# A change to a kernel

A Trainium2 kernel in Tile for eight cores. Each change is traced through the code before it is run; then its result is given, and at the end why.

## The inputs

From the reference program:

~~~python
kernel_name = 'mk_conv_attn_hybrid_d2_conv_nhwc96_b0d37e'
~~~

The reference program's inputs, by name, type and shape, before any split over the cores:

~~~text
x: bfloat16 [4, 64, 64, 96]
L0_conv_ln_gamma: bfloat16 [96]
L0_conv_ln_beta: bfloat16 [96]
L0_conv_W_in: bfloat16 [96, 4896]
L0_conv_b_in: bfloat16 [4896]
L0_conv_W_out: bfloat16 [96, 96]
L0_conv_b_out: bfloat16 [96]
L1_attn_Wqkv: bfloat16 [96, 288]
L1_attn_bqkv: bfloat16 [288]
L1_attn_Wff: bfloat16 [96, 96]
L1_attn_bff: bfloat16 [96]
L1_ffn_W1: bfloat16 [384, 96]
L1_ffn_b1: bfloat16 [384]
L1_ffn_W2: bfloat16 [96, 384]
L1_ffn_b2: bfloat16 [96]
~~~

## The kernel

This version passes the check below.

~~~python
import numpy as np
import ml_dtypes
import concourse.bass as bass
from concourse import mybir
from concourse.libnrt import get_dma_mask_from_physical, logical_to_physical_core_id
from concourse.libnrt import PhysicalAddress
BF = mybir.dt.bfloat16
F32 = mybir.dt.float32
F16 = mybir.dt.float16
U16 = mybir.dt.uint16
AL = mybir.AluOpType
AF = mybir.ActivationFunctionType
ET = mybir.EngineType
LNEXP = "natural_log_exp_and_others"
NU = 24
C = 96
H = 48
T = 4096
CH = 512
NCH = T // CH
NG = 4
GRP = 512
MAGIC = float(3 * 2 ** 30)
def input_shard_spec():
    return {"x": (("core_a", "core_b"), None, None, None)}
def _tables():
    bf = np.zeros((128, 128 + 144 + 96 + 96 + 64 + 96 + 64 * 12), np.float32)
    off = {}
    pos = 0
    def put(name, arr):
        nonlocal pos
        off[name] = (pos, arr.shape[0], arr.shape[1])
        bf[: arr.shape[0], pos:pos + arr.shape[1]] = arr
        pos += arr.shape[1]
    put("ident", np.eye(128, dtype=np.float32))
    ind = np.zeros((128, 144), np.float32)
    for cg in range(3):
        for p in range(128):
            ind[p, cg * 48 + cg * 16 + p // 8] = 1.0
    put("ind", ind)
    j = -1.0 / 96.0
    jhi = float(np.float32(j).astype(ml_dtypes.bfloat16))
    put("jhi", np.full((96, 96), jhi, np.float32))
    put("jlo", np.full((96, 96), j - jhi, np.float32))
    oh = np.zeros((96, 64), np.float32)
    for k in range(8):
        oh[:, k * 8 + k] = 1.0
    put("oh", oh)
    hm = np.zeros((96, 96), np.float32)
    for h in range(6):
        hm[h * 16:(h + 1) * 16, h * 16:(h + 1) * 16] = 0.25
    put("hm", hm)
    sel = np.zeros((8, 8 * 96), np.float32)
    for k in range(8):
        sel[k, k * 96:(k + 1) * 96] = 1.0
    put("sel", sel)
    f = np.zeros((96, 288), np.float32)
    f[:, 0:96] = np.eye(96) - 1.0 / 96.0
    for c in range(96):
        g = c // 3
        f[g * 3:(g + 1) * 3, 96 + c] = 1.0 / 3.0
    f[:, 192:288] = np.eye(96)
    return bf.astype(ml_dtypes.bfloat16), off, f
def kernel(tc, ins, outs):
    nc = tc.nc
    out = outs[0]
    x = ins["x"]
    tab, off, ftab = _tables()
    tab_d = nc.inline_tensor(tab, name="tab_bf")
    ftab_d = nc.inline_tensor(ftab, name="tab_f32")
    one_d = (nc.inline_tensor(np.ones((1, T), ml_dtypes.bfloat16), name="one_bf"),
             nc.inline_tensor(np.ones((1, T), np.float16), name="one_hf"))
    W_in, b_in = ins["L0_conv_W_in"], ins["L0_conv_b_in"]
    with (
        tc.sbuf_pool(name="const", bufs=1) as cp,
        tc.sbuf_pool(name="work", bufs=2) as wp,
    ):
        yo = cp.tile([H, NG * GRP], BF, name="yo")
        s1o = cp.tile([C, C], BF, name="s1o")
        gath = cp.tile([128, 8, NG, 384], BF, name="gath")
        with tc.collective(
            replica_groups=[list(range(8))],
            shared_outs=[yo[:], s1o[:], gath[:]],
            sems=6 + NG,
        ) as cc, tc.manual_schedule():
            body(nc, tc, cc, ins, out, x, tab, off, tab_d, ftab_d, one_d, W_in, b_in,
                 cp, wp, yo, s1o, gath)
def peer(arm, rank):
    logical = arm.logical - arm.logical % 8 + rank
    phys = logical_to_physical_core_id(logical, arm.node_id_4)
    pa = PhysicalAddress.from_phys(phys, node_id=arm.node_id_4)
    return pa, get_dma_mask_from_physical(arm.pa.phys, phys)
def body(nc, tc, cc, ins, out, x, tab, off, tab_d, ftab_d, one_d, W_in, b_in,
         cp, wp, yo, s1o, gath):
    nc.scalar.preload_act_table_set(LNEXP)
    tabs = cp.tile([128, tab.shape[1]], BF, name="tabs")
    nc.sync.dma_start(out=tabs[:, 0:128], in_=tab_d[:, 0:128])
    xt = cp.tile([128, 8, 4, C], BF, name="xt")
    xv = x.rearrange("b h w c -> (b h w) c").rearrange("(m p j) c -> p m j c", p=128, j=4)
    for i, eng in enumerate((nc.scalar, nc.sync, nc.scalar, nc.sync)):
        eng.dma_start(out=xt[:, 2 * i:2 * i + 2], in_=xv[:, 2 * i:2 * i + 2])
    nc.scalar.dma_start(out=tabs[:, 128:], in_=tab_d[:, 128:])
    ftabs = cp.tile([C, 288], F32, name="ftabs")
    nc.gpsimd.dma_start(out=ftabs[:], in_=ftab_d[:, :])
    def K(name):
        o, r, n = off[name]
        return tabs[0:r, o:o + n]
    ident = K("ident")
    i96 = ident[0:C, 0:C]
    hb_sp = nc.sync.partition_id() % 2
    hb_pe = nc.tensor.partition_id() % 2
    NW = 3 * H + 3 * 768
    W = cp.tile([C + 1, NW], BF, name="W")
    b_in2 = b_in.rearrange("(o n) -> o n", o=1)
    big_in = W_in[:, 3 * C:].rearrange("c (k n) -> c k n", k=3)
    big_b = b_in2[:, 3 * C:].rearrange("c (k n) -> c k n", k=3)
    for base, dst in ((2 * C, 0), (0, H)):
        nc.sync.dma_start(out=W[0:C, dst:dst + H], in_=W_in[:, bass.ds(hb_sp * H + base, H)])
        nc.sync.dma_start(out=W[C:C + 1, dst:dst + H], in_=b_in2[:, bass.ds(hb_sp * H + base, H)])
    Wv = W[:, 3 * H:].rearrange("c (k n) -> c k n", k=3)
    nc.sync.dma_start(out=Wv[0:C], in_=big_in[:, :, bass.ds(hb_sp * 768, 768)])
    nc.sync.dma_start(out=Wv[C:C + 1], in_=big_b[:, :, bass.ds(hb_sp * 768, 768)])
    nc.sync.dma_start(out=W[0:C, 2 * H:3 * H], in_=W_in[:, bass.ds(hb_sp * H + C, H)])
    nc.sync.dma_start(out=W[C:C + 1, 2 * H:3 * H], in_=b_in2[:, bass.ds(hb_sp * H + C, H)])
    AO, BO, CO = 3 * H, 3 * H + 768, 3 * H + 1536
    xT = cp.tile([C + 1, T], BF, name="xT")
    xn = cp.tile([C + 1, T], F16, name="xn")
    ua = cp.tile([C + 1, NG * GRP], BF, name="ua")
    nc.gpsimd.dma_start(out=xT[C:C + 1, :], in_=one_d[0][:, :])
    nc.gpsimd.dma_start(out=xn[C:C + 1, :], in_=one_d[1][:, :])
    gam8 = cp.tile([8, C], BF, name="gam8")
    nc.gpsimd.dma_start(out=gam8[:], in_=ins["L0_conv_ln_gamma"].rearrange("(o n) -> o n", o=1).to_broadcast([8, C]))
    betab = cp.tile([C, 1], BF, name="betab")
    nc.gpsimd.dma_start(out=betab[:], in_=ins["L0_conv_ln_beta"].rearrange("(n o) -> n o", o=1))
    w1 = cp.tile([128, 3, C], BF, name="w1")
    nc.gpsimd.dma_start(out=w1[:], in_=ins["L1_ffn_W1"].rearrange("(b p) c -> p b c", p=128))
    w2 = cp.tile([C, 384], BF, name="w2")
    nc.gpsimd.dma_start(out=w2[:], in_=ins["L1_ffn_W2"][:, :])
    b1 = cp.tile([128, 3, 1], BF, name="b1")
    nc.gpsimd.dma_start(out=b1[:], in_=ins["L1_ffn_b1"].rearrange("(b p o) -> p b o", p=128, o=1))
    b2 = cp.tile([128, C], BF, name="b2")
    nc.gpsimd.dma_start(out=b2[:], in_=ins["L1_ffn_b2"].rearrange("(o n) -> o n", o=1).to_broadcast([128, C]))
    Ib = cp.tile([C + 1, C], BF, name="Ib")
    nc.gpsimd.dma_start(out=Ib[0:C, :], in_=tab_d[0:C, 0:C])
    nc.gpsimd.dma_start(out=Ib[C:C + 1, :], in_=ins["L0_conv_b_out"].rearrange("(o n) -> o n", o=1))
    Wqkv = cp.tile([C + 1, 288], BF, name="Wqkv")
    nc.gpsimd.dma_start(out=Wqkv[0:C, :], in_=ins["L1_attn_Wqkv"][:, :])
    nc.gpsimd.dma_start(out=Wqkv[C:C + 1, :], in_=ins["L1_attn_bqkv"].rearrange("(o n) -> o n", o=1))
    Wff = cp.tile([C, C], BF, name="Wff")
    nc.gpsimd.dma_start(out=Wff[:], in_=ins["L1_attn_Wff"][:, :])
    bff = cp.tile([1, C], BF, name="bff")
    nc.gpsimd.dma_start(out=bff[:], in_=ins["L1_attn_bff"].rearrange("(o n) -> o n", o=1))
    nc.gpsimd.dma_start(out=ua[C:C + 1, :], in_=one_d[0][:, 0:NG * GRP])
    Wo = cp.tile([H, 2, C], BF, name="Wo")
    nc.sync.dma_start(out=Wo[:, 0, :], in_=ins["L0_conv_W_out"][bass.ds(hb_sp * H, H), :])
    nc.sync.dma_start(out=Wo[:, 1, :], in_=ins["L0_conv_W_out"][bass.ds(H - hb_sp * H, H), :])
    eps = cp.tile([128, 2], F32, name="eps")
    nc.vector.memset(eps[:, 0:1], 1e-5)
    nc.vector.memset(eps[:, 1:2], 1e-3)
    ones = cp.tile([128, 512], BF, name="ones")
    nc.vector.memset(ones[:], 1.0)
    onef = cp.tile([1, C], F32, name="onef")
    nc.vector.memset(onef[:], 1.0)
    du = cp.tile([C, T + 1], F16, name="du")
    nc.vector.memset(du[:, 0:1], 0.0)
    gd = cp.tile([H, T], F16, name="gd")
    ysb = cp.tile([H, 2, NG * GRP], BF, name="ysb")
    tsb = cp.tile([C, NG * GRP], BF, name="tsb")
    M = cp.tile([C + 1, C], BF, name="M")
    W1T = cp.tile([C, 3, 128], F16, name="W1T")
    W2T = cp.tile([128, 3, C], F16, name="W2T")
    b1f = cp.tile([128, 3], F32, name="b1f")
    b2h = cp.tile([128, C], F16, name="b2h")
    WqT = cp.tile([C, C + 1], BF, name="WqT")
    s1 = cp.tile([C, C], BF, name="s1")
    n1 = cp.tile([C, C], BF, name="n1")
    e97 = cp.tile([1, C + 1], BF, name="e97")
    nc.vector.memset(e97[:], 0.0)
    nc.vector.memset(e97[:, C:C + 1], 1.0)
    def q_mul(ap16):
        u = ap16.bitcast(U16)
        nc.vector.tensor_scalar(u, u, MAGIC, MAGIC, AL.add, AL.subtract)
    def norm(src, dst, n, alloc, between):
        hold = {}
        def one():
            zc = alloc([C, n], "zc")
            nc.tensor.matmul(zc[:], i96, src, start=True, stop=False)
            nc.tensor.matmul(zc[:], K("jhi"), src, start=False, stop=False)
            nc.tensor.matmul(zc[:], K("jlo"), src, start=False, stop=True)
            hold["sq"] = sq = wp.tile([C, n], BF, name="sq2")
            nc.scalar.activation(sq[:], zc[:], AF.Square)
            hold["zs"] = zs = wp.tile([C, n], BF, name="zs")
            nc.vector.tensor_copy(zs[:], zc[:])
        def two():
            vs = alloc([1, n], "vv")
            nc.tensor.matmul(vs[:], ones[0:C, 0:1], hold["sq"][:], start=True, stop=True)
            lv = wp.tile([1, n], F32, name="lv2", bufs=1)
            nc.scalar.activation(lv[:], vs[:], AF.Ln, bias=eps[0:1, 0:1], scale=1.0 / 96.0)
            hold["rf"] = rf = wp.tile([1, n], F16, name="rf2")
            nc.scalar.activation(rf[:], lv[:], AF.Exp, scale=-0.5)
        def three():
            rb = alloc([C, n], "rb")
            nc.tensor.matmul(rb[:], oneh[0:1, 0:C], hold["rf"][:], start=True, stop=True)
            nc.vector.tensor_tensor(dst, hold["zs"][:], rb[:], AL.mult)
        return one, two, three
    oneh = cp.tile([1, C], F16, name="oneh")
    nc.vector.memset(oneh[:], 1.0)
    with (
        tc.psum_pool(name="psb", bufs=2) as psb,
        tc.psum_pool(name="psm", bufs=1) as psm,
    ):
        scan_phase(**{k: v for k, v in locals().items()})
    with tc.psum_pool(name="pst", bufs=1) as pst:
        tail_phase(**{k: v for k, v in locals().items() if k not in ("psb", "psm")})
def scan_phase(nc, tc, cc, ins, cp, wp, psb, psm, yo, s1o, xt, K, ident, i96, hb_pe, W, AO, BO, CO,
               gam8, betab, Wo, Ib, Wqkv, Wff, bff, w1, w2, b1, b2, eps, ones, xT, xn, ua, du, gd, ysb, tsb,
               M, W1T, W2T, b1f, b2h, WqT, s1, n1, e97, q_mul, norm, ftabs, **_):
    def big(shape, dt, name):
        return psb.tile(shape, dt, name=name, tag="big")
    def misc(shape, name, dt=F32):
        return psm.tile(shape, dt, name=name, tag="misc", bufs=2)
    def warm(n):
        p = misc([128, CH], "warm")
        for _ in range(n):
            nc.tensor.matmul(p[:], ones[:, 0:128], ones[:], start=True, stop=True)
    warm(7)
    bst = cp.tile([C, 8, 6], F32, name="bst")
    for m in range(8):
        tp = big([C, 4, 128], BF, "tp") if m % 2 else misc([C, 4, 128], "tp", BF)
        for j in range(4):
            nc.tensor.transpose(tp[:, j, :], xt[:, m, j, :], ident)
        nc.vector.bn_stats(bst[:, m, :], tp[:].rearrange("c j p -> c (j p)"))
        nc.scalar.copy(xT[0:C, m * CH:(m + 1) * CH].rearrange("c (p j) -> c j p", j=4), tp[:])
    warm(8)
    st = cp.tile([C, 8], F32, name="st")
    nc.vector.bn_aggr(st[:, 0:2], bst[:].rearrange("c a b -> c (a b)"))
    nc.vector.scalar_tensor_tensor(st[:, 1:2], st[:, 0:1], st[:, 0:1], st[:, 1:2], AL.mult, AL.add)
    gs = misc([C, 2], "gs")
    nc.tensor.matmul(gs[:], ftabs[:, 96:192], st[:, 0:2], start=True, stop=True)
    nc.vector.tensor_copy(st[:, 2:4], gs[:])
    nc.vector.scalar_tensor_tensor(st[:, 4:5], st[:, 2:3], st[:, 2:3], st[:, 3:4], AL.mult, AL.subtract)
    nc.scalar.activation(st[:, 5:6], st[:, 4:5], AF.Ln, bias=eps[0:C, 0:1], scale=-1.0)
    nc.scalar.activation(st[:, 6:7], st[:, 5:6], AF.Exp, scale=-0.5)
    W1 = cp.tile([C + 1, C], F16, name="Wcen")
    nc.vector.scalar_tensor_tensor(st[:, 7:8], st[:, 2:3], -1.0, st[:, 6:7], AL.mult, AL.mult)
    nc.vector.tensor_scalar(W1[0:C, :], ftabs[:, 0:96], st[:, 6:7], None, AL.mult)
    po = misc([1, C], "po")
    nc.tensor.matmul(po[:], st[:, 7:8], ftabs[:, 0:96], start=True, stop=True)
    nc.vector.tensor_copy(W1[C:C + 1, :], po[:])
    selg = cp.tile([8, 8, C], F16, name="selg")
    nc.gpsimd.tensor_tensor(selg[:], K("sel").rearrange("p (a b) -> p a b", a=8),
                            gam8[:, None, :].to_broadcast([8, 8, C]), AL.mult)
    betaf = cp.tile([C, 1], F32, name="betaf")
    nc.gpsimd.tensor_copy(betaf[:], betab[:])
    oh = K("oh").rearrange("p (a b) -> p a b", a=8)
    vs = psm.tile([8, CH], F32, name="vs", tag="kv", bufs=1)
    for i in range(4):
        zp = big([C, 2, CH], F32, "zp")
        for j in range(2):
            m = 2 * i + j
            nc.tensor.matmul(zp[:, j, :], W1[:], xT[:, m * CH:(m + 1) * CH], start=True, stop=True)
        sq = wp.tile([C, 2, CH], BF, name="sq")
        nc.scalar.activation(sq[:], zp[:], AF.Square)
        nc.vector.tensor_copy(xn[0:C, 2 * i * CH:2 * (i + 1) * CH].rearrange("c (a b) -> c a b", a=2), zp[:])
        for j in range(2):
            m = 2 * i + j
            nc.tensor.matmul(vs[:], oh[:, m, :], sq[:, j, :], start=(m == 0), stop=(m == 7))
    warm(6)
    lv = wp.tile([8, CH], F32, name="lv", bufs=1)
    nc.scalar.activation(lv[:], vs[:], AF.Ln, bias=eps[0:8, 1:2], scale=1.0 / 96.0)
    rf = wp.tile([8, CH], F16, name="rf", bufs=1)
    nc.scalar.activation(rf[:], lv[:], AF.Exp, scale=-0.5)
    w1h = cp.tile([128, 3, C], F16, name="w1h")
    w1b = cp.tile([128, 3, C], BF, name="w1b")
    w2h = cp.tile([C, 384], F16, name="w2h")
    w2b = cp.tile([C, 384], BF, name="w2b")
    b1h = cp.tile([128, 3], F16, name="b1h")
    for h_, o_ in ((w1h[:], w1[:]), (w2h[:], w2[:]), (b1h[:], b1[:, :, 0]), (b2h[:], b2[:])):
        nc.vector.tensor_copy(h_, o_)
    for h_ in (w1h, w2h, b1h, b2h):
        q_mul(h_[:])
    nc.vector.tensor_copy(w1b[:], w1h[:])
    nc.vector.tensor_copy(w2b[:], w2h[:])
    nc.vector.tensor_copy(b1f[:], b1h[:])
    def weights(b):
        tp = misc([C, 128], "tw1", BF)
        nc.tensor.transpose(tp[:], w1b[:, b, :], ident)
        nc.scalar.copy(W1T[:, b, :], tp[:])
        tp2 = misc([128, C], "tw2", BF)
        nc.tensor.transpose(tp2[:], w2b[:, b * 128:(b + 1) * 128], i96)
        nc.scalar.copy(W2T[:, b, :], tp2[:])
    def wq():
        tq = misc([C, C + 1], "tq", BF)
        nc.tensor.transpose(tq[:], Wqkv[:, 0:C], ident[0:C + 1, 0:C + 1])
        nc.scalar.copy(WqT[:], tq[:])
    def scale(m):
        sl = slice(m * CH, (m + 1) * CH)
        rb = misc([C, CH], "rb")
        nc.tensor.matmul(rb[:], selg[:, m, :], rf[:], start=True, stop=True)
        nc.vector.tensor_tensor(xn[0:C, sl], xn[0:C, sl], rb[:], AL.mult)
        eng = nc.vector if m == 0 else nc.gpsimd
        eng.tensor_scalar(xn[0:C, sl], xn[0:C, sl], 1.0, betaf[:], AL.mult, AL.add)
    def delta(m):
        sl = slice(m * CH, (m + 1) * CH)
        dup = misc([C, CH], "dup")
        nc.tensor.matmul(dup[:], W[:, 0:C], xn[:, sl], start=True, stop=True)
        nc.scalar.copy(du[:, m * CH + 1:(m + 1) * CH + 1], dup[:])
    def gate(m):
        sl = slice(m * CH, (m + 1) * CH)
        gp = misc([H, CH], "gp")
        nc.tensor.matmul(gp[:], W[:, C:C + H], xn[:, sl], start=True, stop=True)
        gsb = wp.tile([H, CH], F16, name="gsb")
        nc.scalar.activation(gsb[:], gp[:], AF.Sigmoid)
        nc.vector.tensor_tensor(gd[:, sl], gsb[:], du[0:H, m * CH + 1:(m + 1) * CH + 1], AL.mult)
    rows = {}
    def spread(m):
        c0 = m * CH
        dbc = wp.tile([128, 3, CH], F16, name="dbc")
        ubc = wp.tile([128, 3, CH], F16, name="ubc")
        for cg in range(3):
            nc.sync.dma_start(out=dbc[:, cg, :],
                              in_=du[cg * 16:(cg + 1) * 16, c0:c0 + CH].rearrange("(a o) t -> a o t", o=1).to_broadcast([16, 8, CH]))
            nc.sync.dma_start(out=ubc[:, cg, :],
                              in_=du[H + cg * 16:H + (cg + 1) * 16, c0 + 1:c0 + 1 + CH].rearrange("(a o) t -> a o t", o=1).to_broadcast([16, 8, CH]))
        rows[m] = dbc, ubc
    ind = K("ind").rearrange("p (a b) -> p a b", a=3)
    xTv = xT[:].rearrange("c (k h w) -> c k h w", h=2, w=256)
    a_s, b_s, c_s, ap_, bp_, g_, cg_, yp_ = ({} for _ in range(8))
    def proj(k):
        m, cg = divmod(k, 3)
        c0 = m * CH
        for base, name, dst, bufs in ((AO, "pa", a_s, 3), (BO, "pb", b_s, 3), (CO, "pc", c_s, 4)):
            p = big([128, 2, CH], F32, name)
            for sh in range(2):
                o = base + cg * 256 + sh
                nc.tensor.matmul(p[:, sh, :], W[:, o:o + 255:2], xn[:, c0:c0 + CH], start=True, stop=True)
            dst[k] = wp.tile([128, 2, CH], F16, name=name + "s", bufs=bufs)
            nc.scalar.copy(dst[k][:], p[:])
    def mul_a(k):
        m, cg = divmod(k, 3)
        ap_[k] = wp.tile([128, 2, CH], F16, name="ap_")
        nc.vector.tensor_tensor(ap_[k][:], a_s.pop(k)[:], rows[m][0][:, cg:cg + 1, :].to_broadcast([128, 2, CH]), AL.mult)
    def mul_b(k):
        m, cg = divmod(k, 3)
        bp_[k] = wp.tile([128, 2, CH], F16, name="bp_", bufs=3)
        nc.gpsimd.tensor_tensor(bp_[k][:], b_s.pop(k)[:], rows[m][1][:, cg:cg + 1, :].to_broadcast([128, 2, CH]), AL.mult)
    def scan(k, sh):
        if sh == 0:
            g_[k] = wp.tile([128, 2, CH], BF, name="g%d" % (k % 3))
        init = 0.0 if k < 3 else g_[k - 3][:, sh, CH - 1:CH]
        nc.vector.tensor_tensor_scan(g_[k][:, sh, :], ap_[k][:, sh, :], bp_[k][:, sh, :], init, AL.mult, AL.add)
    def mul_c(k):
        cg_[k] = wp.tile([128, 2, CH], BF, name="cgp", bufs=3)
        eng = nc.vector if k % 3 == 0 else nc.gpsimd
        eng.tensor_tensor(cg_[k][:], c_s.pop(k)[:], g_[k][:], AL.mult)
    def total(k):
        m, cg = divmod(k, 3)
        if cg == 0:
            yp_[m] = psm.tile([H, CH], F32, name="yp", tag="y", bufs=1)
        for sh in range(2):
            nc.tensor.matmul(yp_[m][:], ind[:, cg, :], cg_[k][:, sh, :],
                             start=(cg == 0 and sh == 0), stop=(cg == 2 and sh == 1))
    def finish(m):
        c0 = m * CH
        nc.vector.tensor_tensor(ysb[:, :, m * 256:(m + 1) * 256],
                                yp_[m][:].rearrange("c (h w) -> c h w", h=2),
                                gd[:, c0:c0 + CH].rearrange("c (h w) -> c h w", h=2), AL.mult)
    def send(idx, k0, k1):
        cs = slice(k0 * 256, k1 * 256)
        for arm in tc.SwitchCoreId([ET.Pool], n=128):
            r = arm.logical % 8
            pa, mask = peer(arm, r ^ 1)
            cc.remote_dma(yo[:, cs], ysb[:, 1 - r % 2, cs], remote_sem=cc.sems[idx],
                          pid=pa.pnc, routing_id=pa.rid, dma_engine_mask=mask)
    def arrive(idx, k0, k1):
        cs = slice(k0 * 256, k1 * 256)
        cc.wait_inc(cc.sems[idx], 16, acquire=[yo[:, cs]])
    kvp = [None]
    def post(k0, k1):
        n = (k1 - k0) * 256
        cs = slice(k0 * 256, k1 * 256)
        nt = n // 128
        hold = {}
        def first():
            tp = misc([C, n], "tps")
            nc.tensor.matmul(tp[:], Ib[:], xTv[:, k0:k1, bass.ds(hb_pe, 1), :], start=True, stop=False)
            nc.tensor.matmul(tp[:], Wo[:, 0, :], ysb[:, bass.ds(hb_pe, 1), cs], start=False, stop=False)
            nc.tensor.matmul(tp[:], Wo[:, 1, :], yo[:, cs], start=False, stop=True)
            nc.scalar.copy(tsb[:, cs], tp[:])
        def kv():
            kvs = hold["kvs"] = wp.tile([128, 4, 192], BF, name="kvs")
            for q in range(nt // 2):
                kvt = misc([128, 384], "kvt")
                for s in range(2):
                    o = k0 * 256 + (2 * q + s) * 128
                    nc.tensor.matmul(kvt[:, s * 192:(s + 1) * 192], ua[:, o:o + 128], Wqkv[:, C:3 * C],
                                     start=True, stop=True)
                nc.scalar.copy(kvs[:, 2 * q:2 * q + 2, :], kvt[:].rearrange("p (s e) -> p s e", s=2))
        def outer():
            if kvp[0] is None:
                kvp[0] = psm.tile([C, C], F32, name="kvp", tag="kv", bufs=1)
            kvs = hold["kvs"]
            for s in range(nt):
                nc.tensor.matmul(kvp[0][:], kvs[:, s, 96:192], kvs[:, s, 0:96],
                                 start=(k0 == 0 and s == 0), stop=(k1 == 8 and s == nt - 1))
        return [first, *norm(tsb[:, cs], ua[0:C, cs], n, misc, None), kv, outer]
    jobs = {}
    def at(slot, fn, *args):
        jobs.setdefault(slot, []).append((fn, args))
    for m in range(2, 8):
        at(m - 2, scale, m)
    for m in range(2, 8):
        at(m - 1, delta, m)
        at(3 * m - 3, spread, m)
    for m in range(8):
        at(m, gate, m)
    for b in range(3):
        at(8 + b, weights, b)
    at(11, wq)
    at(7, nc.scalar.preload_act_table_set, LNEXP)
    plan = [(0, 0, 2, 8), (1, 2, 4, 14), (2, 4, 6, 20), (3, 6, 7, 23), (4, 7, 8, 25)]
    for idx, k0, k1, s0 in plan:
        at(s0, send, idx, k0, k1)
        at(s0 + 1, arrive, idx, k0, k1)
        for i, fn in enumerate(post(k0, k1)):
            at(s0 + 2 + i, fn)
    scale(0)
    delta(0)
    spread(0)
    scale(1)
    delta(1)
    proj(0)
    proj(1)
    spread(1)
    mul_b(0)
    mul_a(0)
    last = max(jobs)
    for k in range(last + 1):
        if 0 <= k - 2 < NU:
            total(k - 2)
        if k + 2 < NU:
            proj(k + 2)
        if k < NU:
            scan(k, 0)
        if k + 1 < NU:
            mul_b(k + 1)
            mul_a(k + 1)
        if k < NU:
            scan(k, 1)
        if 0 <= k - 1 < NU:
            mul_c(k - 1)
        if 0 <= k - 2 < NU and (k - 2) % 3 == 2:
            finish((k - 2) // 3)
        for fn, args in jobs.get(k, ()):
            fn(*args)
    nc.vector.tensor_tensor(s1[:], kvp[0][:], K("hm"), AL.mult)
    for arm in tc.SwitchCoreId([ET.Pool], n=128):
        pa, mask = peer(arm, (arm.logical % 8) ^ 1)
        cc.remote_dma(s1o[:], s1[:], remote_sem=cc.sems[5], pid=pa.pnc, routing_id=pa.rid, dma_engine_mask=mask)
    cc.wait_inc(cc.sems[5], 16, acquire=[s1o[:]])
    n1p = misc([C, C], "n1p")
    nc.tensor.matmul(n1p[:], s1[:], Wff[:], start=True, stop=False)
    nc.tensor.matmul(n1p[:], s1o[:], Wff[:], start=False, stop=True)
    nc.vector.tensor_copy(n1[:], n1p[:])
    mp = misc([C + 1, C], "mp")
    nc.tensor.matmul(mp[:], WqT[:], n1[:], start=True, stop=False)
    nc.tensor.matmul(mp[:], e97[:], bff[:], start=False, stop=True)
    nc.vector.tensor_copy(M[:], mp[:])
def tail_phase(nc, tc, cc, out, cp, wp, pst, gath, i96, tsb, ua, M, W1T, W2T, b1f, b2h, q_mul, norm, **_):
    ov = out.rearrange("b h w c -> b (h w c)").rearrange("b (k h q e) -> b k h q e", k=8, h=2, q=64)
    def alloc(shape, name):
        return pst.tile(shape, F32, name=name)
    def group(grp):
        gs_ = slice(grp * GRP, (grp + 1) * GRP)
        t2 = wp.tile([C, GRP], BF, name="t2", bufs=4)
        xq = wp.tile([C, GRP], F16, name="xq")
        hold = {}
        def start():
            t2p = alloc([C, GRP], "t2p")
            nc.tensor.matmul(t2p[:], i96, tsb[:, gs_], start=True, stop=False)
            nc.tensor.matmul(t2p[:], M[:], ua[:, gs_], start=False, stop=True)
            nc.scalar.copy(t2[:], t2p[:])
        one, two, three = norm(t2[:], xq[:], GRP, alloc, None)
        def quant():
            three()
            q_mul(xq[:])
        def hidden():
            h1 = wp.tile([128, 3, GRP], F16, name="h1", bufs=1)
            h2 = hold["h2"] = wp.tile([128, 3, GRP], F16, name="h2")
            for b in range(3):
                hp = pst.tile([128, GRP], F32, name="hp", bufs=2)
                nc.tensor.matmul(hp[:], W1T[:, b, :], xq[:], start=True, stop=True)
                nc.scalar.copy(h1[:, b, :], hp[:])
                nc.vector.tensor_scalar(h2[:, b, :], h1[:, b, :], b1f[:, b:b + 1], 0.0, AL.add, AL.max)
            q_mul(h2[:])
        def final():
            h2 = hold["h2"]
            yq = alloc([128, 4, C], "yq")
            for j in range(4):
                for b in range(3):
                    nc.tensor.matmul(yq[:, j, :], h2[:, b, j:GRP:4], W2T[:, b, :], start=(b == 0), stop=(b == 2))
            y1 = wp.tile([128, 4, C], F16, name="y1")
            nc.scalar.copy(y1[:], yq[:])
            rs = alloc([128, 4, C], "rs")
            for j in range(4):
                nc.tensor.matmul(rs[:, j, :], t2[:, j:GRP:4], i96, start=True, stop=True)
            y2 = wp.tile([128, 4, C], F16, name="y2")
            nc.vector.tensor_tensor(y2[:], y1[:], b2h[:, None, :].to_broadcast([128, 4, C]), AL.add)
            fin = hold["fin"] = wp.tile([128, 384], BF, name="fin", bufs=4)
            nc.vector.tensor_tensor(fin[:].rearrange("p (a b) -> p a b", a=4), rs[:], y2[:], AL.add)
        def ship():
            fin = hold["fin"]
            sem = cc.sems[6 + grp]
            for arm in tc.SwitchCoreId([ET.Pool, ET.SP], n=128):
                r = arm.logical % 8
                if r == 0:
                    cnt = 0
                    for s in range(1, 8):
                        ps = logical_to_physical_core_id(arm.logical + s, arm.node_id_4)
                        cnt += bin(get_dma_mask_from_physical(ps, arm.pa.phys)).count("1")
                    cc.wait_inc(sem, cnt, acquire=[gath[:]])
                    for s in range(8):
                        src = fin[:] if s == 0 else gath[:, s, grp, :]
                        for kk in range(2):
                            nc.sync.dma_start(out=ov[s // 2, 2 * grp + kk, s % 2],
                                              in_=src[kk * 64:(kk + 1) * 64, :])
                else:
                    pa, mask = peer(arm, 0)
                    cc.remote_dma(gath[:, r, grp, :], fin[:], remote_sem=sem,
                                  pid=pa.pnc, routing_id=pa.rid, dma_engine_mask=mask)
        return [start, one, two, quant, hidden, final, ship]
    stages = [group(grp) for grp in range(NG)]
    for step in range(NG + 6):
        for grp in range(NG):
            if 0 <= step - grp < 7:
                stages[grp][step - grp]()
~~~

## The check

Each version is built for the chip and then run in the instruction-level simulator with its race detector on. The run must end, and the outputs must be finite and agree with the reference within bounds. A version can fail by a data race, a semaphore race, a deadlock, NaN or inf, wrong values, a read of memory that it has not written, or a refusal by the build. The simulator fills memory that was never written with NaN and refuses most reads of bytes that still belong to an earlier tile. Tile gives a tile its slot at its first write; tiles of one tag take their slots in the order in which the code first writes them, while other ready work may be reordered; a deadlock over slots is found when the kernel is built. The race detector takes semaphore waits and drains, with what follows from them, as order. Queue order serves between TensorE's matmuls and transposes, except in the row-tile case below; on another engine it does not order a compute instruction's write after an earlier compute instruction's read, whatever the distance. It also counts as data races, when nothing orders them, two engines on one PSUM bank and 32-partition quadrant, reads included; two matmuls from different row tiles of one tiling mode into one bank and quadrant; and two Pool instructions in which different Q7 cores both read or both write the same 16 partitions, the cores being counted from each operand's start partition. A wait on an engine's compute instruction covers its earlier compute instructions. Most reads of SBUF or PSUM bytes last written under another tensor's name are refused, padding included.

## Change 1, to the kernel above

~~~diff
--- before.py
+++ after.py
@@ -110,7 +110,8 @@
     hb_sp = nc.sync.partition_id() % 2
     hb_pe = nc.tensor.partition_id() % 2
     NW = 3 * H + 3 * 768
-    W = cp.tile([C + 1, NW], BF, name="W")
+    W = cp.tile([128, NW], BF, name="W")
+    nc.vector.memset(W[C:128, :], 0.0)
     b_in2 = b_in.rearrange("(o n) -> o n", o=1)
     big_in = W_in[:, 3 * C:].rearrange("c (k n) -> c k n", k=3)
     big_b = b_in2[:, 3 * C:].rearrange("c (k n) -> c k n", k=3)
@@ -123,11 +124,11 @@
     nc.sync.dma_start(out=W[0:C, 2 * H:3 * H], in_=W_in[:, bass.ds(hb_sp * H + C, H)])
     nc.sync.dma_start(out=W[C:C + 1, 2 * H:3 * H], in_=b_in2[:, bass.ds(hb_sp * H + C, H)])
     AO, BO, CO = 3 * H, 3 * H + 768, 3 * H + 1536
-    xT = cp.tile([C + 1, T], BF, name="xT")
-    xn = cp.tile([C + 1, T], F16, name="xn")
-    ua = cp.tile([C + 1, NG * GRP], BF, name="ua")
-    nc.gpsimd.dma_start(out=xT[C:C + 1, :], in_=one_d[0][:, :])
-    nc.gpsimd.dma_start(out=xn[C:C + 1, :], in_=one_d[1][:, :])
+    xT = cp.tile([128, T], BF, name="xT")
+    xn = cp.tile([128, T], F16, name="xn")
+    nc.vector.memset(xT[C:128, :], 1.0)
+    nc.vector.memset(xn[C:128, :], 1.0)
+    ua = cp.tile([128, NG * GRP], BF, name="ua")
     gam8 = cp.tile([8, C], BF, name="gam8")
     nc.gpsimd.dma_start(out=gam8[:], in_=ins["L0_conv_ln_gamma"].rearrange("(o n) -> o n", o=1).to_broadcast([8, C]))
     betab = cp.tile([C, 1], BF, name="betab")
@@ -140,17 +141,19 @@
     nc.gpsimd.dma_start(out=b1[:], in_=ins["L1_ffn_b1"].rearrange("(b p o) -> p b o", p=128, o=1))
     b2 = cp.tile([128, C], BF, name="b2")
     nc.gpsimd.dma_start(out=b2[:], in_=ins["L1_ffn_b2"].rearrange("(o n) -> o n", o=1).to_broadcast([128, C]))
-    Ib = cp.tile([C + 1, C], BF, name="Ib")
+    Ib = cp.tile([128, C], BF, name="Ib")
+    nc.vector.memset(Ib[C:128, :], 0.0)
     nc.gpsimd.dma_start(out=Ib[0:C, :], in_=tab_d[0:C, 0:C])
     nc.gpsimd.dma_start(out=Ib[C:C + 1, :], in_=ins["L0_conv_b_out"].rearrange("(o n) -> o n", o=1))
-    Wqkv = cp.tile([C + 1, 288], BF, name="Wqkv")
+    Wqkv = cp.tile([128, 288], BF, name="Wqkv")
+    nc.vector.memset(Wqkv[C:128, :], 0.0)
     nc.gpsimd.dma_start(out=Wqkv[0:C, :], in_=ins["L1_attn_Wqkv"][:, :])
     nc.gpsimd.dma_start(out=Wqkv[C:C + 1, :], in_=ins["L1_attn_bqkv"].rearrange("(o n) -> o n", o=1))
     Wff = cp.tile([C, C], BF, name="Wff")
     nc.gpsimd.dma_start(out=Wff[:], in_=ins["L1_attn_Wff"][:, :])
     bff = cp.tile([1, C], BF, name="bff")
     nc.gpsimd.dma_start(out=bff[:], in_=ins["L1_attn_bff"].rearrange("(o n) -> o n", o=1))
-    nc.gpsimd.dma_start(out=ua[C:C + 1, :], in_=one_d[0][:, 0:NG * GRP])
+    nc.vector.memset(ua[C:128, :], 1.0)
     Wo = cp.tile([H, 2, C], BF, name="Wo")
     nc.sync.dma_start(out=Wo[:, 0, :], in_=ins["L0_conv_W_out"][bass.ds(hb_sp * H, H), :])
     nc.sync.dma_start(out=Wo[:, 1, :], in_=ins["L0_conv_W_out"][bass.ds(H - hb_sp * H, H), :])
@@ -166,7 +169,8 @@
     gd = cp.tile([H, T], F16, name="gd")
     ysb = cp.tile([H, 2, NG * GRP], BF, name="ysb")
     tsb = cp.tile([C, NG * GRP], BF, name="tsb")
-    M = cp.tile([C + 1, C], BF, name="M")
+    M = cp.tile([128, C], BF, name="M")
+    nc.vector.memset(M[C:128, :], 0.0)
     W1T = cp.tile([C, 3, 128], F16, name="W1T")
     W2T = cp.tile([128, 3, C], F16, name="W2T")
     b1f = cp.tile([128, 3], F32, name="b1f")
@@ -184,9 +188,8 @@
         hold = {}
         def one():
             zc = alloc([C, n], "zc")
-            nc.tensor.matmul(zc[:], i96, src, start=True, stop=False)
-            nc.tensor.matmul(zc[:], K("jhi"), src, start=False, stop=False)
-            nc.tensor.matmul(zc[:], K("jlo"), src, start=False, stop=True)
+            nc.tensor.matmul(zc[:], P16[:], src, start=True, stop=True)
+            yield
             hold["sq"] = sq = wp.tile([C, n], BF, name="sq2")
             nc.scalar.activation(sq[:], zc[:], AF.Square)
             hold["zs"] = zs = wp.tile([C, n], BF, name="zs")
@@ -194,6 +197,7 @@
         def two():
             vs = alloc([1, n], "vv")
             nc.tensor.matmul(vs[:], ones[0:C, 0:1], hold["sq"][:], start=True, stop=True)
+            yield
             lv = wp.tile([1, n], F32, name="lv2", bufs=1)
             nc.scalar.activation(lv[:], vs[:], AF.Ln, bias=eps[0:1, 0:1], scale=1.0 / 96.0)
             hold["rf"] = rf = wp.tile([1, n], F16, name="rf2")
@@ -201,8 +205,11 @@
         def three():
             rb = alloc([C, n], "rb")
             nc.tensor.matmul(rb[:], oneh[0:1, 0:C], hold["rf"][:], start=True, stop=True)
+            yield
             nc.vector.tensor_tensor(dst, hold["zs"][:], rb[:], AL.mult)
         return one, two, three
+    P16 = cp.tile([C, C], F16, name="P16")
+    nc.vector.tensor_copy(P16[:], ftabs[:, 0:96])
     oneh = cp.tile([1, C], F16, name="oneh")
     nc.vector.memset(oneh[:], 1.0)
     with (
@@ -241,7 +248,8 @@
     nc.vector.scalar_tensor_tensor(st[:, 4:5], st[:, 2:3], st[:, 2:3], st[:, 3:4], AL.mult, AL.subtract)
     nc.scalar.activation(st[:, 5:6], st[:, 4:5], AF.Ln, bias=eps[0:C, 0:1], scale=-1.0)
     nc.scalar.activation(st[:, 6:7], st[:, 5:6], AF.Exp, scale=-0.5)
-    W1 = cp.tile([C + 1, C], F16, name="Wcen")
+    W1 = cp.tile([128, C], F16, name="Wcen")
+    nc.vector.memset(W1[C:128, :], 0.0)
     nc.vector.scalar_tensor_tensor(st[:, 7:8], st[:, 2:3], -1.0, st[:, 6:7], AL.mult, AL.mult)
     nc.vector.tensor_scalar(W1[0:C, :], ftabs[:, 0:96], st[:, 6:7], None, AL.mult)
     po = misc([1, C], "po")
@@ -254,6 +262,11 @@
     nc.gpsimd.tensor_copy(betaf[:], betab[:])
     oh = K("oh").rearrange("p (a b) -> p a b", a=8)
     vs = psm.tile([8, CH], F32, name="vs", tag="kv", bufs=1)
+    sqs = []
+    def square_sum(i):
+        for j in range(2):
+            m = 2 * i + j
+            nc.tensor.matmul(vs[:], oh[:, m, :], sqs[i][:, j, :], start=(m == 0), stop=(m == 7))
     for i in range(4):
         zp = big([C, 2, CH], F32, "zp")
         for j in range(2):
@@ -262,10 +275,12 @@
         sq = wp.tile([C, 2, CH], BF, name="sq")
         nc.scalar.activation(sq[:], zp[:], AF.Square)
         nc.vector.tensor_copy(xn[0:C, 2 * i * CH:2 * (i + 1) * CH].rearrange("c (a b) -> c a b", a=2), zp[:])
-        for j in range(2):
-            m = 2 * i + j
-            nc.tensor.matmul(vs[:], oh[:, m, :], sq[:, j, :], start=(m == 0), stop=(m == 7))
-    warm(6)
+        sqs.append(sq)
+        if i:
+            square_sum(i - 1)
+    warm(2)
+    square_sum(3)
+    warm(5)
     lv = wp.tile([8, CH], F32, name="lv", bufs=1)
     nc.scalar.activation(lv[:], vs[:], AF.Ln, bias=eps[0:8, 1:2], scale=1.0 / 96.0)
     rf = wp.tile([8, CH], F16, name="rf", bufs=1)
@@ -285,35 +300,47 @@
     def weights(b):
         tp = misc([C, 128], "tw1", BF)
         nc.tensor.transpose(tp[:], w1b[:, b, :], ident)
-        nc.scalar.copy(W1T[:, b, :], tp[:])
         tp2 = misc([128, C], "tw2", BF)
         nc.tensor.transpose(tp2[:], w2b[:, b * 128:(b + 1) * 128], i96)
+        yield
+        nc.scalar.copy(W1T[:, b, :], tp[:])
         nc.scalar.copy(W2T[:, b, :], tp2[:])
     def wq():
         tq = misc([C, C + 1], "tq", BF)
-        nc.tensor.transpose(tq[:], Wqkv[:, 0:C], ident[0:C + 1, 0:C + 1])
+        nc.tensor.transpose(tq[:], Wqkv[0:C + 1, 0:C], ident[0:C + 1, 0:C + 1])
+        yield
         nc.scalar.copy(WqT[:], tq[:])
     def scale(m):
         sl = slice(m * CH, (m + 1) * CH)
         rb = misc([C, CH], "rb")
         nc.tensor.matmul(rb[:], selg[:, m, :], rf[:], start=True, stop=True)
+        yield
         nc.vector.tensor_tensor(xn[0:C, sl], xn[0:C, sl], rb[:], AL.mult)
-        eng = nc.vector if m == 0 else nc.gpsimd
+    def shift(m):
+        yield
+        sl = slice(m * CH, (m + 1) * CH)
+        eng = nc.vector if m < 2 else nc.gpsimd
         eng.tensor_scalar(xn[0:C, sl], xn[0:C, sl], 1.0, betaf[:], AL.mult, AL.add)
     def delta(m):
         sl = slice(m * CH, (m + 1) * CH)
         dup = misc([C, CH], "dup")
         nc.tensor.matmul(dup[:], W[:, 0:C], xn[:, sl], start=True, stop=True)
+        yield
         nc.scalar.copy(du[:, m * CH + 1:(m + 1) * CH + 1], dup[:])
     def gate(m):
         sl = slice(m * CH, (m + 1) * CH)
         gp = misc([H, CH], "gp")
         nc.tensor.matmul(gp[:], W[:, C:C + H], xn[:, sl], start=True, stop=True)
-        gsb = wp.tile([H, CH], F16, name="gsb")
-        nc.scalar.activation(gsb[:], gp[:], AF.Sigmoid)
-        nc.vector.tensor_tensor(gd[:, sl], gsb[:], du[0:H, m * CH + 1:(m + 1) * CH + 1], AL.mult)
-    rows = {}
+        yield
+        gsb[m] = wp.tile([H, CH], F16, name="gsb")
+        nc.scalar.activation(gsb[m][:], gp[:], AF.Sigmoid)
+    def gate_mul(m):
+        yield
+        sl = slice(m * CH, (m + 1) * CH)
+        nc.vector.tensor_tensor(gd[:, sl], gsb[m][:], du[0:H, m * CH + 1:(m + 1) * CH + 1], AL.mult)
+    rows, gsb = {}, {}
     def spread(m):
+        yield
         c0 = m * CH
         dbc = wp.tile([128, 3, CH], F16, name="dbc")
         ubc = wp.tile([128, 3, CH], F16, name="ubc")
@@ -326,10 +353,11 @@
     ind = K("ind").rearrange("p (a b) -> p a b", a=3)
     xTv = xT[:].rearrange("c (k h w) -> c k h w", h=2, w=256)
     a_s, b_s, c_s, ap_, bp_, g_, cg_, yp_ = ({} for _ in range(8))
-    def proj(k):
+    groups = ((AO, "pa", a_s, 3), (BO, "pb", b_s, 3), (CO, "pc", c_s, 4))
+    def proj(k, which):
         m, cg = divmod(k, 3)
         c0 = m * CH
-        for base, name, dst, bufs in ((AO, "pa", a_s, 3), (BO, "pb", b_s, 3), (CO, "pc", c_s, 4)):
+        for base, name, dst, bufs in groups[which]:
             p = big([128, 2, CH], F32, name)
             for sh in range(2):
                 o = base + cg * 256 + sh
@@ -366,6 +394,7 @@
                                 yp_[m][:].rearrange("c (h w) -> c h w", h=2),
                                 gd[:, c0:c0 + CH].rearrange("c (h w) -> c h w", h=2), AL.mult)
     def send(idx, k0, k1):
+        yield
         cs = slice(k0 * 256, k1 * 256)
         for arm in tc.SwitchCoreId([ET.Pool], n=128):
             r = arm.logical % 8
@@ -373,6 +402,7 @@
             cc.remote_dma(yo[:, cs], ysb[:, 1 - r % 2, cs], remote_sem=cc.sems[idx],
                           pid=pa.pnc, routing_id=pa.rid, dma_engine_mask=mask)
     def arrive(idx, k0, k1):
+        yield
         cs = slice(k0 * 256, k1 * 256)
         cc.wait_inc(cc.sems[idx], 16, acquire=[yo[:, cs]])
     kvp = [None]
@@ -386,16 +416,20 @@
             nc.tensor.matmul(tp[:], Ib[:], xTv[:, k0:k1, bass.ds(hb_pe, 1), :], start=True, stop=False)
             nc.tensor.matmul(tp[:], Wo[:, 0, :], ysb[:, bass.ds(hb_pe, 1), cs], start=False, stop=False)
             nc.tensor.matmul(tp[:], Wo[:, 1, :], yo[:, cs], start=False, stop=True)
+            yield
             nc.scalar.copy(tsb[:, cs], tp[:])
         def kv():
             kvs = hold["kvs"] = wp.tile([128, 4, 192], BF, name="kvs")
+            kvt = []
             for q in range(nt // 2):
-                kvt = misc([128, 384], "kvt")
+                kvt.append(misc([128, 384], "kvt"))
                 for s in range(2):
                     o = k0 * 256 + (2 * q + s) * 128
-                    nc.tensor.matmul(kvt[:, s * 192:(s + 1) * 192], ua[:, o:o + 128], Wqkv[:, C:3 * C],
+                    nc.tensor.matmul(kvt[q][:, s * 192:(s + 1) * 192], ua[:, o:o + 128], Wqkv[:, C:3 * C],
                                      start=True, stop=True)
-                nc.scalar.copy(kvs[:, 2 * q:2 * q + 2, :], kvt[:].rearrange("p (s e) -> p s e", s=2))
+            yield
+            for q in range(nt // 2):
+                nc.scalar.copy(kvs[:, 2 * q:2 * q + 2, :], kvt[q][:].rearrange("p (s e) -> p s e", s=2))
         def outer():
             if kvp[0] is None:
                 kvp[0] = psm.tile([C, C], F32, name="kvp", tag="kv", bufs=1)
@@ -403,43 +437,58 @@
             for s in range(nt):
                 nc.tensor.matmul(kvp[0][:], kvs[:, s, 96:192], kvs[:, s, 0:96],
                                  start=(k0 == 0 and s == 0), stop=(k1 == 8 and s == nt - 1))
+            yield
         return [first, *norm(tsb[:, cs], ua[0:C, cs], n, misc, None), kv, outer]
     jobs = {}
     def at(slot, fn, *args):
         jobs.setdefault(slot, []).append((fn, args))
+    def table():
+        yield
+        nc.scalar.preload_act_table_set(LNEXP)
     for m in range(2, 8):
         at(m - 2, scale, m)
-    for m in range(2, 8):
-        at(m - 1, delta, m)
+        at(m - 1, shift, m)
+        at(m, delta, m)
         at(3 * m - 3, spread, m)
     for m in range(8):
         at(m, gate, m)
+        at(m + 1, gate_mul, m)
+    at(8, table)
     for b in range(3):
-        at(8 + b, weights, b)
-    at(11, wq)
-    at(7, nc.scalar.preload_act_table_set, LNEXP)
+        at(9 + b, weights, b)
+    at(12, wq)
     plan = [(0, 0, 2, 8), (1, 2, 4, 14), (2, 4, 6, 20), (3, 6, 7, 23), (4, 7, 8, 25)]
     for idx, k0, k1, s0 in plan:
         at(s0, send, idx, k0, k1)
         at(s0 + 1, arrive, idx, k0, k1)
         for i, fn in enumerate(post(k0, k1)):
             at(s0 + 2 + i, fn)
-    scale(0)
-    delta(0)
-    spread(0)
-    scale(1)
-    delta(1)
-    proj(0)
-    proj(1)
-    spread(1)
+    def run(fn, *args):
+        for _ in fn(*args):
+            pass
+    run(scale, 0)
+    run(shift, 0)
+    run(delta, 0)
+    run(spread, 0)
+    proj(0, slice(0, 3))
+    run(scale, 1)
+    run(shift, 1)
+    run(delta, 1)
+    proj(1, slice(0, 3))
+    run(spread, 1)
     mul_b(0)
     mul_a(0)
     last = max(jobs)
     for k in range(last + 1):
+        if k + 2 < NU:
+            proj(k + 2, slice(0, 1))
         if 0 <= k - 2 < NU:
             total(k - 2)
+        now = [fn(*args) for fn, args in jobs.get(k, ())]
+        for job in now:
+            next(job, None)
         if k + 2 < NU:
-            proj(k + 2)
+            proj(k + 2, slice(1, 3))
         if k < NU:
             scan(k, 0)
         if k + 1 < NU:
@@ -451,8 +500,8 @@
             mul_c(k - 1)
         if 0 <= k - 2 < NU and (k - 2) % 3 == 2:
             finish((k - 2) // 3)
-        for fn, args in jobs.get(k, ()):
-            fn(*args)
+        for job in now:
+            next(job, None)
     nc.vector.tensor_tensor(s1[:], kvp[0][:], K("hm"), AL.mult)
     for arm in tc.SwitchCoreId([ET.Pool], n=128):
         pa, mask = peer(arm, (arm.logical % 8) ^ 1)
@@ -465,7 +514,7 @@
     mp = misc([C + 1, C], "mp")
     nc.tensor.matmul(mp[:], WqT[:], n1[:], start=True, stop=False)
     nc.tensor.matmul(mp[:], e97[:], bff[:], start=False, stop=True)
-    nc.vector.tensor_copy(M[:], mp[:])
+    nc.vector.tensor_copy(M[0:C + 1, :], mp[:])
 def tail_phase(nc, tc, cc, out, cp, wp, pst, gath, i96, tsb, ua, M, W1T, W2T, b1f, b2h, q_mul, norm, **_):
     ov = out.rearrange("b h w c -> b (h w c)").rearrange("b (k h q e) -> b k h q e", k=8, h=2, q=64)
     def alloc(shape, name):
@@ -479,10 +528,11 @@
             t2p = alloc([C, GRP], "t2p")
             nc.tensor.matmul(t2p[:], i96, tsb[:, gs_], start=True, stop=False)
             nc.tensor.matmul(t2p[:], M[:], ua[:, gs_], start=False, stop=True)
+            yield
             nc.scalar.copy(t2[:], t2p[:])
         one, two, three = norm(t2[:], xq[:], GRP, alloc, None)
         def quant():
-            three()
+            yield from three()
             q_mul(xq[:])
         def hidden():
             h1 = wp.tile([128, 3, GRP], F16, name="h1", bufs=1)
@@ -493,6 +543,7 @@
                 nc.scalar.copy(h1[:, b, :], hp[:])
                 nc.vector.tensor_scalar(h2[:, b, :], h1[:, b, :], b1f[:, b:b + 1], 0.0, AL.add, AL.max)
             q_mul(h2[:])
+            yield
         def final():
             h2 = hold["h2"]
             yq = alloc([128, 4, C], "yq")
@@ -506,8 +557,9 @@
                 nc.tensor.matmul(rs[:, j, :], t2[:, j:GRP:4], i96, start=True, stop=True)
             y2 = wp.tile([128, 4, C], F16, name="y2")
             nc.vector.tensor_tensor(y2[:], y1[:], b2h[:, None, :].to_broadcast([128, 4, C]), AL.add)
-            fin = hold["fin"] = wp.tile([128, 384], BF, name="fin", bufs=4)
-            nc.vector.tensor_tensor(fin[:].rearrange("p (a b) -> p a b", a=4), rs[:], y2[:], AL.add)
+            fin = hold["fin"] = gath[:, 0, grp, :]
+            nc.vector.tensor_tensor(fin.rearrange("p (a b) -> p a b", a=4), rs[:], y2[:], AL.add)
+            yield
         def ship():
             fin = hold["fin"]
             sem = cc.sems[6 + grp]
@@ -519,18 +571,18 @@
                         ps = logical_to_physical_core_id(arm.logical + s, arm.node_id_4)
                         cnt += bin(get_dma_mask_from_physical(ps, arm.pa.phys)).count("1")
                     cc.wait_inc(sem, cnt, acquire=[gath[:]])
-                    for s in range(8):
-                        src = fin[:] if s == 0 else gath[:, s, grp, :]
-                        for kk in range(2):
-                            nc.sync.dma_start(out=ov[s // 2, 2 * grp + kk, s % 2],
-                                              in_=src[kk * 64:(kk + 1) * 64, :])
+                    for kk in range(2):
+                        nc.sync.dma_start(out=ov[:, 2 * grp + kk].rearrange("b h q e -> q b h e"),
+                                          in_=gath[kk * 64:(kk + 1) * 64, :, grp, :].rearrange("q (b h) e -> q b h e", b=4))
                 else:
                     pa, mask = peer(arm, 0)
-                    cc.remote_dma(gath[:, r, grp, :], fin[:], remote_sem=sem,
+                    cc.remote_dma(gath[:, r, grp, :], fin, remote_sem=sem,
                                   pid=pa.pnc, routing_id=pa.rid, dma_engine_mask=mask)
+            yield
         return [start, one, two, quant, hidden, final, ship]
     stages = [group(grp) for grp in range(NG)]
     for step in range(NG + 6):
         for grp in range(NG):
             if 0 <= step - grp < 7:
-                stages[grp][step - grp]()
+                for _ in stages[grp][step - grp]():
+                    pass
~~~

### Trace

1. The hunks, in order:
 - W, xT, xn, ua, Ib, Wqkv and M grow from 97 to 128 partitions. Memsets of `[C:128]` replace the DMAs of ones.
 - `norm` uses one matmul with `P16` (fp16). Its three stages become generators with a `yield` between matmul and evacuation.
 - `Wcen` grows to 128 rows.
 - `square_sum` trails by one trip, and `warm(6)` becomes 2 + 5.
 - `weights`, `wq`, `scale`, `delta`, `gate`, `first` and `kv` are split at a `yield`. `shift`, `gate_mul` and `table` are new, and `gsb` becomes a dict.
 - `proj` takes a slice. Job slots move, and the main loop runs first halves before `proj(k + 2, slice(1, 3))` and second halves at the end.
 - M is written at `[0:C + 1]`.
 - The tail writes `fin` into `gath[:, 0, grp, :]` and ships with two larger DMAs.

2. Are the padded rows defined, and is the arithmetic unchanged? The memsets cover partitions 96 to 127 of W, Ib, Wqkv, Wcen and M with 0.0, and of xT, xn and ua with 1.0. Row 96 is then overwritten by the bias DMA or by `tensor_copy`, a tracked write after write. Rows 97 to 127 contribute 1 × 0. Start partition 96 with 32 partitions is a whole quadrant. `wq` slices `Wqkv[0:C + 1, ...]`, so its transpose stays 97 rows. This closes.

3. `P16` is fp16 against a bf16 moving operand. The passing code already multiplies bf16 `W` by fp16 `xn`, so the mix builds. `P16` is written from `ftabs` before `scan_phase` is called. The entries 95/96 and -1/96 round by at most about 2^-11 relative, which gives a small error in a normalised value. No sizeable value fault follows.

4. The `sq` pool has two slots: trip i=2 needs the slot of sqs[0], whose reader `square_sum(0)` is issued at i=1. The last pair is read by `square_sum(3)`. The start flag at m=0 and the stop flag at m=7 are kept. Closed.

5. Chunk order: `scale(2)` runs in slot 0, `shift(2)` in slot 1, `delta(2)` and `gate(2)` in slot 2, `gate_mul(2)` and `spread(2)` in slot 3. `mul_a(6)` at k=5 is the first user of rows[2]. For m=7: scale 5, shift 6, delta and gate 7, gate_mul 8, spread 18, with `mul_a(21)` at k=20. In slot 1 `gate_mul(0)` is registered ahead of `gate(1)`, so two `gsb` slots suffice. Data order is sound.

6. `fin` in `gath`: peers write only `gath[:, r, ...]` with r from 1 to 7 on core 0, so slot 0 has only the local DVE write. The store views have shape 64 × 4 × 2 × 384 on both sides. The `acquire=[gath[:]]` wait precedes the SP reads. Nothing collides.

7. How many `misc` tiles are live at once? `misc` has `bufs=2`. PSUM is full: big uses 2 × 2 banks, misc 2, kv 1 and y 1, which makes 8. In the old code each job evacuated its tile before the next job. Now all first halves of a slot are issued, then proj's pb and pc, and only then the evacuations.
 - Slot 0: rb, gp: two.
 - Slot 1: rb, gp: two.
 - Slot 2: dup(2), rb(4), gp(2): three.
 - Slots 6 and 7: dup, gp: two.
 - Slot 9: tw1, tw2: two.
 - Slot 10: weights(1) gives tw1 and tw2, then `first` of plan entry 0 (8 + 2) gives tps: three.
 - Slot 11: tw1, tw2, then zc: three.
 - Slot 26: two kvt and one zc, but with no proj.

8. Does slot 2 stick? gp needs a slot from dup or rb. The reader of dup is `nc.scalar.copy(du...)`, behind the pb and pc copies on ScalarE. The reader of rb is a DVE `tensor_tensor`, behind scan(2,0), mul_a(3) and scan(2,1), whose inputs come from earlier trips. DVE can therefore free rb without any further PE work. If gp may take whichever slot is freed, slot 2 only stalls; if slots rotate, it already sticks there. Slots 3 to 5 have the same form, each with the DVE reader of rb available.

9. Does slot 10 stick? In code order at k=10:
 - PE: pa(12), total(8), transposes tw1 and tw2, the `first` matmuls into tps, then pb(12) and pc(12).
 - ScalarE: copy pa(12), copy pb(12), copy pc(12), then `nc.scalar.copy(W1T[:, b, :], tp[:])`, `nc.scalar.copy(W2T[:, b, :], tp2[:])`, then the copy of tps.

 The first matmul of `first` writes tps, so it needs a freed misc slot. Both occupied slots belong to tw1 and tw2, and both are read only by ScalarE. Those reads stand behind the copy of pb(12), which needs the pb(12) matmuls. On PE these stand behind the tps matmul. The cycle is tps matmul → W1T copy → pb copy → pb matmul → tps matmul. It holds whichever slot is chosen, since both are freed by the same queue.

10. Could reordering open the cycle? If pb(12) and pc(12) were issued ahead of tps, it would. The body runs under `tc.manual_schedule()`, and the change's purpose is to place matmuls ahead of proj by code order, which reads as engine queues following the written order. The Trainium skill, in its TensorE page, states that matmuls start and complete in program order and only weight loads are pulled ahead. The PSUM page gives ScalarE strict FIFO queues. The hardware thus cannot break the cycle, and only the builder's order could. The printed lines do not define `manual_schedule`, so some doubt remains.

11. Slot 11 repeats the pattern with tw1, tw2 and the zc of `one`. Slot 12 holds the wq tile and `two`'s vv, two tiles, which is fine. At slot 26 the kvt copies stand without a proj ahead of them on ScalarE, so zc gets its slot. The tail runs each generator to its end, so its order matches the old one.

12. Weighing: padding, precision, `gath` and chunk order close. The finding is three misc tiles over two slots, with both releases queued behind work that PE has not yet reached. It is certain if queues keep the written order, and the builder would find it as a slot deadlock. The forecast is a deadlock, first certain at slot 10 and possibly already at slot 2. The remaining chance of a pass rests on reordering by the builder.

Verdict before the run: it deadlocks (chance of passing: 30 in 100).

### Result

The version deadlocked.

~~~text
concourse.bass_interp.DeadlockException: Deadlock detected!
Tile tps_933 (needed by I-934, InstMatmult from kernel.py::416) is waiting for a slot of tag 'misc' of pool 'psm' (bufs=2); all of that tag's slots are held by tw1_929, tw2_931.
Tile dbc_1268 (needed by I-1270, InstDMACopy from kernel.py::348) is waiting for a slot of tag 'dbc' (without tag= or offset=, a tile's tag is its name) of pool 'work' (bufs=2); all of that tag's slots are held by dbc_1029, dbc_911.
If the tiles on a line above must be live at the same time, raise bufs= for their tag or give some of them another tag.
Core 0, ins I-935, InstMatmult from kernel.py::417 deadlocked waiting for instruction I-934, InstMatmult from kernel.py::416 to start in instruction I-935
Core 0, ins I-936, InstMatmult from kernel.py::418 deadlocked waiting for instruction I-935, InstMatmult from kernel.py::417 to start in instruction I-936
Core 0, ins I-938, InstMatmult from kernel.py::364 deadlocked waiting for instruction I-936, InstMatmult from kernel.py::418 to start in instruction I-938
Core 0, ins I-939, InstMatmult from kernel.py::364 deadlocked waiting for instruction I-938, InstMatmult from kernel.py::364 to start in instruction I-939
Core 0, ins I-941, InstTensorCopy from kernel.py::366 deadlocked waiting for instruction I-938, InstMatmult from kernel.py::364 to complete in instruction I-941
Core 0, ins I-941, InstTensorCopy from kernel.py::366 deadlocked waiting for instruction I-939, InstMatmult from kernel.py::364 to complete in instruction I-941
Core 0, ins I-943, InstMatmult from kernel.py::364 deadlocked waiting for instruction I-938, InstMatmult from kernel.py::364 to start in instruction I-943
Core 0, ins I-944, InstMatmult from kernel.py::364 deadlocked waiting for instruction I-938, InstMatmult from concourse/kernel
~~~

## Trying a fix

Steps 9 and 11 found it: `tps_933` (I-934) needs a `misc` slot while `tw1_929` and `tw2_931` hold both, and I-941's copy waits for I-938 behind it. `dbc_1268` is likely only a follower. `weights` must leave slots 10 and 11; slots 8, 9 and 15 have no other `misc` tile.

~~~diff
--- before.py
+++ after.py
@@ -455,6 +455,6 @@
         at(m + 1, gate_mul, m)
     at(8, table)
-    for b in range(3):
-        at(9 + b, weights, b)
+    for b, slot in enumerate((8, 9, 15)):
+        at(slot, weights, b)
     at(12, wq)
     plan = [(0, 0, 2, 8), (1, 2, 4, 14), (2, 4, 6, 20), (3, 6, 7, 23), (4, 7, 8, 25)]
~~~

Slots 8, 9 and 15 then hold two transposes each, slots 10 and 11 one `misc` tile each, slot 12 two. At slot 26 the third tile waits for a copy with no projection ahead of it. No space is added, and the transposed weights are needed only in the tail. The run never reached the later slots or the `gath` shipping, so a race or a refused store there is the main risk. Chance of passing: 75 in 100.

The patched version was refused by the build.

~~~text
ValueError: Unable to balance aps with more than 3 dims for APs out and gath_102 with shapes [64, 4, 2, 384] and [64, 8, 1, 384]; aps [[384, 64], [393216, 4], [24576, 2], [1, 384]] and [[12288, 64], [1536, 8], [1, 1], [1, 384]]
Generated at kernel.py:575
ant_traceback:   File "test.py", line 546, in test_kernel
_ret = kernel(tc, ins, outs)
File "kernel.py", line 86, in kernel
body(nc, tc, cc, ins, out, x, tab, off, tab_d, ftab_d, one_d, W_in, b_in,
File "kernel.py", line 221, in body
tail_phase(**{k: v for k, v in locals().items() if k not in ("psb", "psm")})
File "kernel.py", line 587, in tail_phase
for _ in stages[grp][step - grp]():
File "kernel.py", line 575, in ship
nc.sync.dma_start(out=ov[:, 2 * grp + kk].rearrange("b h q e -> q b h e"),
[cut]
~~~

### A second try, on top of the first

The slot deadlock is no longer reported, so that fault is likely gone; now the build refuses the store in `ship`, which step 6 had closed by its shape alone. The message is cut after the `out=` line. The change merged eight stores per `kk` into one. Its `out` pattern has steps 384, 393216, 24576 and 1 over 64, 4, 2 and 384 elements. The pairs `b` and `h` cannot fold into one dimension: that needs a `b` step of 2 × 24576 = 49152, not 393216. Four dimensions remain, where the message allows three. A repair must fix one of them per DMA. Fixing `h` leaves 64 × 4 × 384 on both sides; the source ranks are then `h`, `h + 2`, `h + 4`, `h + 6`, as in `ov[s // 2, ..., s % 2]`. Fixing `b` would also do, but takes four stores per `kk` instead of two.

~~~diff
--- before.py
+++ after.py
@@ -573,6 +573,7 @@
                     cc.wait_inc(sem, cnt, acquire=[gath[:]])
                     for kk in range(2):
-                        nc.sync.dma_start(out=ov[:, 2 * grp + kk].rearrange("b h q e -> q b h e"),
-                                          in_=gath[kk * 64:(kk + 1) * 64, :, grp, :].rearrange("q (b h) e -> q b h e", b=4))
+                        for h in range(2):
+                            nc.sync.dma_start(out=ov[:, 2 * grp + kk, h].rearrange("b q e -> q b e"),
+                                              in_=gath[kk * 64:(kk + 1) * 64, h:8:2, grp, :])
                 else:
                     pa, mask = peer(arm, 0)
~~~

Each store now has three dimensions of equal sizes on both sides, and four stores per group cover 2 × 2 × 64 × 4 rows, the whole of the group's output once. The slice `h:8:2` has four entries for either `h`. The local write of `fin` into `gath` after an earlier group's `wait_inc` only waits for peers that do not wait for core 0. A race report on `gath`, never yet checked, is the main risk. Chance of passing: 77 in 100.

The patched version passed the check.

The run confirms both patches together: every tile gets its slot, and the split stores build. No race was reported on `gath`; the version was not run on a chip. The patches cure both faults without added waits or `bufs`. Given up are the consecutive slots of `weights` and one store per `kk`, now two. Slots 2 to 5 and 26 still ask for three `misc` tiles and pass because at least one release there needs no later PE work. The first patch was run alone and ended in the refusal of the store; the second was run only on top of it.

## Why change 1 failed

Two rules decide the case. Under `tc.manual_schedule()`, at least one of the slots that a waiting tile can take must have its release free of work queued behind that tile's first write; when every release stands behind such work, the build deadlocks. This follows from the first message and the code. A DMA's two patterns must reduce to at most three dimensions, as the build's refusal says; equal shapes are not enough.

The earlier kernel ran each job to its end after `proj`, so every tile was evacuated before the next job asked for one. Its stores fixed `s // 2` and `s % 2`, so neither dimension entered the pattern. The deadlock hid the second fault: the build did not get as far as refusing `ship` until it was gone.

On a chip. The build stops while the instructions are being ordered, so no program exists and nothing reaches a chip.

The trace in hindsight. Step 9 decided it. Step 6 is right that nothing collides, but it took the equal shapes of the store views as enough, and the build refused them. Step 5 is false in a detail: "`mul_a(6)` at k=5 is the first user of rows[2]". `mul_b(k + 1)` stands before `mul_a(k + 1)`, so `mul_b(6)` is first, also at k=5; the chunk order is unaffected. Step 2's "Row 96 is then overwritten" holds only for the five zeroed tiles; in xT, xn and ua row 96 keeps its 1.0, so the arithmetic stands.

The first result settles step 8's doubt, since slots 2 to 5 were passed, and step 10's, since ordering did not move pb ahead of tps. Step 10 rested on the unprinted `manual_schedule`. Step 11's case at slot 11 was never reached as written: the patched version leaves one `misc` tile there. Its reading of slot 26 is borne out, because that slot is unchanged in the patched version. The misc counts of step 7 hold on recount.

To carry over. When jobs are split into matmul and evacuation halves so that several are open at once, count the live tiles of each tag per slot against `bufs`. Where there are too many, check whether every held tile's release, which needs all of its reads, is queued behind work that follows the waiting matmul; one release that is not is enough. When DMAs are merged, count the dimensions left after folding the steps, not only the shapes.
